# A change to a kernel

A Trainium2 kernel in Tile for eight cores. Each change is traced through the code before it is run; then its result is given, and at the end why.

## The inputs

From the reference program:

~~~python
kernel_name = 'mk_adj_preln_d4_adj_r2_753952'
~~~

The reference program's inputs, by name, type and shape, before any split over the cores:

~~~text
x: bfloat16 [1354, 256]
adj: bfloat16 [1354, 1354]
L0_gnn_Wq: bfloat16 [256, 256]
L0_gnn_bq: bfloat16 [256]
L0_gnn_Wk: bfloat16 [256, 256]
L0_gnn_bk: bfloat16 [256]
L0_gnn_Wv: bfloat16 [256, 256]
L0_gnn_bv: bfloat16 [256]
L1_gnn_W_sa: bfloat16 [256, 256]
L1_gnn_a_sa: bfloat16 [1, 512]
L1_gnn_W_gcnb: bfloat16 [256, 256]
L1_gnn_b_gcnb: bfloat16 [256]
L1_gnn_Wa: bfloat16 [1, 512]
L1_gnn_ba: bfloat16 [1]
L1_gnn_Wb: bfloat16 [1, 512]
L1_gnn_bb: bfloat16 [1]
L2_gnn_W: bfloat16 [256, 256]
L2_gnn_b: bfloat16 [256]
L3_gnn_W: bfloat16 [256, 256]
L3_gnn_U: bfloat16 [256, 256]
~~~

## The kernel

This version passes the check below. Parts that the changes do not touch are left out, as marked.

~~~python
import numpy as np
import ml_dtypes
import concourse.bass as bass
from concourse import mybir
BF = mybir.dt.bfloat16
F32 = mybir.dt.float32
AF = mybir.ActivationFunctionType
OP = mybir.AluOpType
AX = mybir.AxisListType
N, D, NC = 1354, 256, 8
Q = 170
NT = (96, 74)
WT = (96, 80)
NCH = (6, 5)
C0 = (0, 6)
C = 11
BIG = 1.0e30
VW = 258
BANKS = ((0, 3), (3, 3), (6, 3), (9, 2))
TBANKS = (((0, 5), (5, 5), (10, 1)), ((0, 6), (6, 5)))
ALL = [list(range(NC))]
def input_shard_spec():
    return {}
# ... lines 24 to 37 left out
def kernel(tc, ins, outs):
    with tc.manual_schedule():
        _body(tc, ins, outs)
def _body(tc, ins, outs):
# ... lines 42 to 50 left out
    def within(v, lo, hi):
        return nc.s_assert_within(v, lo, hi, skip_runtime_bounds_check_because=why)
# ... lines 53 to 55 left out
    with tc.sbuf_pool(name="sb", bufs=1) as sb, tc.psum_pool(name="ps", bufs=1) as ps:
        def S(shape, dt, name):
            return sb.tile(shape, dt, name=name)
        def bank(name, dt=F32):
            return ps.tile([128, 512 if dt == F32 else 1024], dt, name=name, tag="st", bufs=5)
        def small(name, dt=F32):
            return ps.tile([128, 512 if dt == F32 else 1024], dt, name=name, tag="sm", bufs=3)
# ... lines 63 to 66 left out
        W = {}
        def wtile(nm):
            W[nm] = S([128, 2, D], BF, nm + "_s")
        def loadw(nm, eng):
            if nm not in W:
                wtile(nm)
            eng.dma_start(out=W[nm][:], in_=ins[nm][:, :].rearrange("(k p) f -> p k f", p=128))
        def loadr(nm, n, eng):
            W[nm] = S([1, n], BF, nm + "_s")
            src = ins[nm]
            src = src[:].unsqueeze(0) if len(src.shape) == 1 else src[:, :]
            eng.dma_start(out=W[nm][:], in_=src)
# ... lines 79 to 84 left out
        warm_act = S([1, 2], F32, "warm_act")
        act.activation(warm_act[:, 0:1], warm_src[0:1, 0:1], AF.Exp)
        def warm(n, cols=512):
            w = small("warm")
            for _ in range(n):
                pe.matmul(w[:, 0:cols], warm_src[:, 0:128], warm_src[:, 0:cols], start=True, stop=True)
        loadw("L0_gnn_Wv", act)
        ident = S([128, 128], BF, "ident")
        onesb = S([128, 176], BF, "onesb")
        mhalf = S([128, 2], F32, "mhalf")
        pool.memset(onesb[:], 1.0)
        pool.affine_select(ident[:], onesb[:, 0:128], pattern=[[-1, 128]], compare_op=OP.is_equal,
                           fill=0.0, base=0, channel_multiplier=1)
        pool.memset(mhalf[:], -0.5)
        onesf = S([1, 1], F32, "onesf")
        pool.memset(onesf[:], 1.0)
        ident2 = S([128, 128], BF, "ident2")
        dve.tensor_scalar(ident2[:], ident[:], 2.0, None, OP.mult)
        adjn = S([96, 2, NC * Q], BF, "adjn")
        pool.memset(adjn[:, :, N:NC * Q], 0.0)
        adj = ins["adj"]
        sp.dma_start(out=adjn[0:96, 0, 0:N], in_=adj[bass.ds(row0, 96), :])
# ... lines 107 to 116 left out
        pid16 = S([128, 1], F32, "pid16")
        sp.dma_start(out=pid16[:], in_=pid_d[bass.ds(sp.snap(pid * 128), 128), :])
        hn = [S([96, 2, D], BF, f"hn{i}") for i in range(4)]
        yn = S([96, 2, D], BF, "yn")
        ht = {i: S([128, 2, 176], BF, f"ht{i}") for i in (0, 1, 3)}
        gh = [[S([128, NCH[t], VW if i in (0, 3) else D], BF, f"gh{i}{t}") for t in range(2)] for i in range(4)]
        vn = {i: S([96, 2, D], BF, f"vn{i}") for i in (0, 3)}
        gt0 = [S([128, 2, NC, WT[t]], BF, f"gta{t}") for t in range(2)]
        gt3 = [S([128, 2, NC, WT[t]], BF, f"gtd{t}") for t in range(2)]
        go = [S([NT[t], NC, D], BF, f"go{t}") for t in range(2)]
        vn1 = S([96, 2, VW], BF, "vn1")
        gv1 = [S([128, NCH[t], VW], BF, f"gv1{t}") for t in range(2)]
        srn = S([96, 2], F32, "srn")
        gsr = [S([128, NCH[t], 1], F32, f"gsr{t}") for t in range(2)]
        er = S([96, 2], F32, "er")
        dr = S([96, 2], F32, "dr")
        adjb = [S([96, 2, NC, WT[t]], BF, f"adjb{t}") for t in range(2)]
        pool.memset(ht[0][:, :, Q:176], 0.0)
        for t in range(2):
            pool.memset(adjb[1][:, t, :, 74:80], 0.0)
        pool.memset(hn[0][64:96, 1, :], 0.0)
        pool.memset(vn[0][64:96, 1, :], 0.0)
        for t in range(2):
            pool.memset(gh[0][t][:, :, D:VW], 1.0)
        warm(6)
        shared = [g[:, :, 0:D] for gg in gh for g in gg] + [g[:] for g in gt0 + gt3 + go] + [g[:] for g in gv1 + gsr]
        with tc.collective(replica_groups=ALL, sems=16, shared_outs=shared) as cc:
            sem = list(cc.sems)
            nsem = [0]
            def send(dst, src, pattern, acquire, **sizes):
                s = sem[nsem[0]]
                nsem[0] += 1
                kw = {"sizes": sizes} if sizes else {}
                inc = cc.remote_dma_broadcast_einops(dst, src, remote_sem=s, repeat=pattern, **kw)
                return (s, inc, acquire)
            def send_all(calls):
                s = sem[nsem[0]]
                total, acquires = 0, []
                for f in calls:
                    i0 = nsem[0]
                    _, inc, acq = f()
                    nsem[0] = i0
                    total += inc
                    acquires += acq
                nsem[0] += 1
                return [(s, total, acquires)]
            def arrive(*tokens):
                for s, inc, acquire in tokens:
                    cc.wait_inc(s, inc, acquire=acquire)
            def send_rows(g, h, t):
                w = WT[t]
                return send(g[t][:, :, 0:D], h[0:w, t, :], "R (a c) f -> S (R a) c f", [g[t][:, :, 0:D]], a=16, c=NCH[t])
            def send_t(g, h, t):
                return send(g[t][:], h[:, :, t * 96:t * 96 + WT[t]], "R p k f -> S p k R f", [g[t][:]])
            def key_t(g, k, c):
                t = 0 if c < 6 else 1
                return g[t][:, k].rearrange("p r f -> p (r f)")[:, c - C0[t]::NCH[t]]
            def key_n(g, c):
                t = 0 if c < 6 else 1
                return g[t][:, c - C0[t]]
            ln = {}
            def layernorm(i, src, pre, post, mid=None):
                st, mv, ve, rs, xc = [], [], [], [], []
                ln[i] = (xc, rs)
                for t in range(2):
                    st.append(S([96, 6], F32, f"st{i}{t}"))
                    mv.append(S([96, 2], F32, f"mv{i}{t}"))
                    ve.append(S([96, 1], F32, f"ve{i}{t}"))
                    rs.append(S([96, 1], F32, f"rs{i}{t}"))
                    xc.append(S([96, D], F32, f"xc{i}{t}"))
                def stats(t):
                    dve.bn_stats(st[t][0:NT[t]], src[0:NT[t], t, :])
                def rstd(t):
                    n = NT[t]
                    dve.bn_aggr(mv[t][0:n], st[t][0:n])
                    dve.tensor_scalar(ve[t][0:n], mv[t][0:n, 1:2], 1e-5, None, OP.add)
                    pool.tensor_tensor(rs[t][0:n], ve[t][0:n], mhalf[0:n, 0:1], OP.pow)
                def center(t):
                    n = NT[t]
                    dve.tensor_scalar(xc[t][0:n], src[0:n, t, :], mv[t][0:n, 0:1], 0.0, OP.subtract, OP.max)
                pre(0)
                stats(0)
                rstd(0)
                center(0)
                pre(1)
                stats(1)
                act.mul(hn[i][0:96, 0, :], xc[0][:], rs[0][:])
                send0 = post(0)
                rstd(1)
                if send0:
                    send0()
                center(1)
                if mid:
                    mid()
                dve.tensor_scalar(hn[i][0:74, 1, :], xc[1][0:74], rs[1][0:74], None, OP.mult)
                send1 = post(1)
                if send1:
                    send1()
            def transpose_own(i, t, eng):
                n = NT[t]
                pt = small(f"pt{i}{t}", BF)
                v = pt[:, 0:192].rearrange("p (k f) -> p k f", k=2)
                for k in range(2):
                    pe.transpose(v[:, k, 0:n], hn[i][0:n, t, k * 128:k * 128 + 128], ident[0:n, 0:n])
                dst = ht[i][:, :, t * 96:t * 96 + n]
                if eng is act:
                    act.copy(dst, v[:, :, 0:n])
                else:
                    dve.tensor_copy(dst, v[:, :, 0:n])
            def col_of(row_ap, n, p, off):
                for j in range(n):
                    pe.matmul(p[:, off + j:off + j + 1], row_ap[:, j * 128:(j + 1) * 128], onesb[0:1, 0:1],
                              start=True, stop=True, skip_group_check=True)
            def transpose_w(w, dst, tag, late=False):
                p = small(tag, BF)
                v = p[:, 0:512].rearrange("p (k f) -> p k f", k=2)
                for dk in range(2):
                    for ek in range(2):
                        pe.transpose(v[:, dk, ek * 128:ek * 128 + 128], w[:, ek, dk * 128:dk * 128 + 128], ident[:])
                if late:
                    return lambda: act.copy(dst[:], v)
                act.copy(dst[:], v)
            def matw(lw, rw, dst, scale, tag):
                p = bank(tag)
                v = p[:].rearrange("p (k f) -> p k f", k=2)
                for dk in range(2):
                    for ek in range(2):
                        pe.matmul(v[:, dk, :], lw[:, ek, dk * 128:dk * 128 + 128], rw[:, ek, :],
                                  start=(dk == 0 and ek == 0), stop=(dk == 1 and ek == 1), skip_group_check=True)
                act.mul(dst[:], v, scale)
            def queries(m, hT, t, tag, eng, bias=None):
                n = NT[t]
                p = small(f"{tag}p{t}")
# ... lines 250 to 264 left out
            def values(i, w, t, p):
                n = NT[t]
                for k in range(2):
                    pe.matmul(p[0:n, t * D:t * D + D], ht[i][:, k, t * 96:t * 96 + n], w[:, k, :],
                              start=(t == 0 and k == 0), stop=(k == 1), skip_group_check=True)
            def values_out(i, t, p, eng):
                n = NT[t]
                (act.copy if eng is act else dve.tensor_copy)(vn[i][0:n, t, :], p[0:n, t * D:t * D + D])
# ... lines 273 to 279 left out
            def adj_blocks(t):
                n = NT[t]
                v = adjn[0:n, t, :].rearrange("p (r f) -> p r f", r=NC)
                dve.tensor_copy(adjb[0][0:n, t], v[:, :, 0:96])
                dve.tensor_copy(adjb[1][0:n, t, :, 0:74], v[:, :, 96:Q])
            adjp = [bank(f"adjp{b}", BF) for b in range(4)]
            def adj_tr(b, t):
                c_, nch = BANKS[b]
                n = NT[t]
                for j in range(nch):
                    kt = 0 if c_ + j < 6 else 1
                    src = adjb[kt][0:n, t].rearrange("p r f -> p (r f)")[:, c_ + j - C0[kt]::NCH[kt]]
                    pe.transpose(adjp[b][:, j * Q + t * 96:j * Q + t * 96 + n], src, ident[0:n, 0:n])
            def adj_evac(b, eng):
                c_, nch = BANKS[b]
                d = adjt[:, c_:c_ + nch, :]
                s = adjp[b][:, 0:nch * Q].rearrange("p (c f) -> p c f", f=Q)
                (act.copy if eng is act else dve.tensor_copy)(d, s)
# ... lines 298 to 311 left out
            def mid0():
                adj_blocks(0)
                adj_tr(0, 0)
                adj_tr(1, 0)
                warm(1, 256)
            wv_out = transpose_w(W["L0_gnn_Wv"], wvT, "wvp", True)
            warm(2)
            layernorm(0, xt, lambda t: None, post0, mid0)
            adj_blocks(1)
            act.mul(c0[:], c0p[:, 0:2], 1.0 / 16.0)
# ... lines 322 to 328 left out
            adj_evac(2, dve)
            g0.append(queries(m0, ht[0], 1, "g0", act, c0))
            vp0 = small("vp0")
            for t in range(2):
                values(0, wvT, t, vp0)
            adj_evac(3, act)
            for t in range(2):
                values_out(0, t, vp0, act)
            e_h0 = send_all([lambda t=t: send_rows(gh[0], vn[0], t) for t in range(2)])
            late = ("L1_gnn_W_gcnb", "L3_gnn_W", "L3_gnn_U")
            for nm in late:
                wtile(nm)
                pool.memset(W[nm][:, 0, 0:1], 0.0)
            adjc = S([128, 11, 176], BF, "adjc")
            pool.memset(adjc[:, :, 0:6], 0.0)
            pool.memset(adjc[:, :, 170:176], 1.0)
            pool.memset(adjc[:, 10, :], 0.0)
            diagt = S([128, C, Q], BF, "diagt")
            pool.memset(diagt[:, 0, 0:1], 0.0)
            pool.memset(wcol[:, :, 0:1], 0.0)
            for j, nm in enumerate(("L1_gnn_a_sa", "L1_gnn_Wa", "L1_gnn_Wb")):
                sp.dma_start(out=wcol[:, j, :], in_=ins[nm][:, :].rearrange("o (j p) -> p (o j)", p=128))
            for nm in late:
                loadw(nm, sp)
            loadr("L1_gnn_b_gcnb", D, sp)
            loadr("L2_gnn_b", D, sp)
            sp.dma_start(out=diagt[:], in_=diag_d[:, :, :])
            o7 = sp.snap((pid // 7) * 6)
            dst0 = within(sp.snap(6 - o7), 0, 6)
            colv = adj[:, bass.ds(within(sp.snap(row0 - o7), 0, 1184), Q)]
            sp.dma_start(out=adjc[:, 0:10, bass.ds(dst0, Q)],
                         in_=colv[0:1280, :].rearrange("(c p) i -> p c i", p=128))
            sp.dma_start(out=adjc[0:74, 10, bass.ds(dst0, Q)], in_=colv[1280:1354, :])
            for h in (hn[1], hn[2], vn[3]):
                pool.memset(h[64:96, 1, :], 0.0)
            pool.memset(yn[64:96, 1, :], 0.0)
            pool.memset(ht[3][:, :, Q:176], 0.0)
            pool.memset(vn1[64:96, 1, :], 0.0)
            pool.memset(vn1[:, :, D + 1:VW], 0.0)
            pool.memset(srn[:], 0.0)
            def view(tile, t, nch):
                return tile[:, 0:nch * NT[t]].rearrange("p (c f) -> p c f", f=NT[t])
            def open_bank(tag, t, b, lhs, rhs, pads=False):
                c_, nch = TBANKS[t][b]
                n = NT[t]
                st = bank(f"{tag}{t}{b}")
                v = view(st, t, nch)
                pads = pads and c_ + nch > 6
                if pads:
                    pe.matmul(v, ident[:], padc[:, c_:c_ + nch].unsqueeze(2).to_broadcast([128, nch, n]),
                              start=True, stop=False, skip_group_check=True)
                pe.matmul(v, lhs[:], rhs[:, c_:c_ + nch, t * 96:t * 96 + n], start=not pads, stop=False, skip_group_check=True)
                return v
            def softmax(i, s, g, gt):
                pm = [S([128, 2, NT[t]], BF, f"pm{i}{t}") for t in range(2)]
                nm = [S([NT[t], 1], BF, f"nm{i}{t}") for t in range(2)]
                et = [S([128, C, NT[t]], BF, f"et{i}{t}") for t in range(2)]
                def dots(t, b, j0=0, j1=9):
                    c_, nch = TBANKS[t][b]
                    for j in range(j0, min(j1, nch)):
                        for k in range(2):
                            pe.matmul(s[t][b][:, j, :], key_t(gt, k, c_ + j), g[t][:, k, :],
                                      start=False, stop=(j == nch - 1 and k == 1), skip_group_check=True)
                def top(t, b):
                    dve.tensor_reduce(pm[t][:, b, :], s[t][b].rearrange("p c f -> p f c"), AX.X, OP.max)
                def fold():
                    dve.tensor_tensor(pm[0][:, 0, :], s[0][2][:, 0, :], pm[0][:, 0, :], OP.max)
                def flip(t):
                    p = small(f"mt{i}{t}", BF)
                    for b in range(2):
                        pe.transpose(p[0:NT[t], b * 128:b * 128 + 128], pm[t][:, b, :], ident[:])
                    return p
                def neg(t, p):
                    dve.tensor_reduce(nm[t][:], p[0:NT[t], 0:256], AX.X, OP.max, negate=True)
                def sub(t):
                    n = NT[t]
                    for b, (c_, nch) in enumerate(TBANKS[t]):
                        pe.matmul(s[t][b], nm[t][:].to_broadcast([n, 128]),
                                  ident[0:n, 0:n].unsqueeze(1).to_broadcast([n, nch, n]),
                                  start=False, stop=True, skip_group_check=True)
                def exp(t):
                    for b, (c_, nch) in enumerate(TBANKS[t]):
                        act.activation(et[t][:, c_:c_ + nch, :], s[t][b], AF.Exp)
                return et, dots, top, fold, flip, neg, sub, exp
            def rowsum(tag, et, t):
                p = small(tag)
                for c in range(C):
                    pe.matmul(p[0:NT[t], 0:1], et[:, c, :], onesb[:, 0:1], start=(c == 0), stop=(c == C - 1), skip_group_check=True)
                return p
            def gather(p, g, w, chunks, n, q0=0):
                v = p[:, 0:2 * n].rearrange("p (k f) -> p k f", k=2)
                for c in chunks:
                    for k in range(2):
                        pe.matmul(v[:, k, :], key_n(g, c)[:, k * 128:k * 128 + 128], w[:, c, q0:q0 + n],
                                  start=(c == 0 and k == 0), stop=(c == C - 1), skip_group_check=True)
                return v
            def evac(v, n, name, eng):
                u = S([128, 2, n], BF, name)
                (act.copy if eng is act else dve.tensor_copy)(u[:], v)
                return u
            def attend(p, et, g, t, width, chunks=range(C)):
                n = NT[t]
                for c in chunks:
                    pe.matmul(p[0:n, 0:width], et[t][:, c, :], key_n(g, c)[:, 0:width],
                              start=(c == 0), stop=(c == C - 1), skip_group_check=True)
            def attend_t(tag, p, et, g, den, eng):
                n = NT[1]
                v = gather(small(f"{tag}p"), g, et[1], range(C), n)
                dp = rowsum(f"{tag}d", den[1], 1)
                u = evac(v, n, tag, eng)
                for k in range(2):
                    pe.matmul(p[0:n, k * 128:k * 128 + 128], u[:, k, :], ident[:], start=(k == 0), stop=(k == 1), skip_group_check=True)
                return dp[0:n, 0:1]
            def project(p, u, w, t, start=True):
                n = NT[t]
                for k in range(2):
                    pe.matmul(p[0:n, 0:D], u[:, k, :], w[:, k, :], start=(start and k == 0), stop=(k == 1), skip_group_check=True)
            def open0(t, b):
                s0[t][b] = open_bank("s0", t, b, ident2, adjt, True)
# ... lines 448 to 502 left out
            for m in range(2):
                for k in range(2):
                    pe.matmul(wp[:, D + m:D + m + 1], wsT[:, k, m * 128:m * 128 + 128], wcol[:, 0, k:k + 1],
                              start=(k == 0), stop=(k == 1), skip_group_check=True)
            den0[1] = attend_t("u01", o0[1], et0, gh[0], et0, act)
            act.mul(whl[:, 0, :], wp[:, D:D + 2], 0.99)
            act.mul(wrb[:], wp[0:96, 0:D], -0.99)
# ... lines 510 to 512 left out
            def pre1(t):
                n = NT[t]
                dve.reciprocal(rd0[0:n, t:t + 1], den0[t])
                if t == 1:
                    dot_r(0)
                dve.scalar_tensor_tensor(x1[0:n, t, :], o0[t][0:n, 0:D], rd0[0:n, t:t + 1], xb[0:n, t, :], OP.mult, OP.add)
                if t == 1:
                    dve.scalar_tensor_tensor(whl[:, 1, :], wp[:, D:D + 2], 0.99, whl[:, 0, :], OP.mult, OP.subtract)
            def key_score(t):
                n = NT[t]
                dve.tensor_tensor(srn[0:n, t:t + 1], dr[0:n, t:t + 1], ln[1][1][t][0:n], OP.mult)
            def scaled_values(t):
                n = NT[t]
                act.activation(er[0:96, t:t + 1], srn[0:96, t:t + 1], AF.Exp, scale=1.0 / 99.0)
                p = small(f"vp1{t}")
                for k in range(2):
                    pe.matmul(p[0:n, 0:D], ht[1][:, k, t * 96:t * 96 + n], W["L1_gnn_W_sa"][:, k, :], start=(k == 0), stop=(k == 1))
                act.mul(vn1[0:n, t, 0:D], p[0:n, 0:D], er[0:n, t:t + 1])
            def post1(t):
                if t == 0:
                    key_score(0)
                    act.copy(cnt[0:1, 0, 0:Q], cnt_p[0:1, 0:Q])
                    e_h1.append(send_rows(gh[1], hn[1], t))
                    transpose_own(1, t, act)
                    slope(t)
                    scaled_values(t)
            slb = bank("slb")
            def slope(t):
                n = NT[t]
                for hl in range(2):
                    for k in range(2):
                        pe.matmul(slb[:, t * 96:t * 96 + n], whl[:, hl, k:k + 1].to_broadcast([128, 128]), ht[1][:, k, t * 96:t * 96 + n],
                                  start=(hl == 0 and k == 0), stop=(hl == 1 and k == 1), skip_group_check=True)
            dot_s = S([96, D], F32, "dot_s")
            def dot_r(t):
                n = NT[t]
                dve.scalar_tensor_tensor(dot_s[0:n, :], ln[1][0][t][0:n], 1.0, wrb[0:n, :], OP.mult, OP.mult, accum_out=dr[0:n, t:t + 1])
            cnt_p = small("cntp")
            for c in range(C):
                pe.matmul(cnt_p[0:1, 0:Q], onesb[:, 0:1], at[:, c, :], start=(c == 0), stop=(c == C - 1), skip_group_check=True)
            cnt = S([1, 2, 176], F32, "cnt")
            pool.memset(cnt[:], 1.0)
            b2f = S([1, D], F32, "b2f")
            pool.tensor_copy(b2f[:], W["L2_gnn_b"][:])
            pb = [bank("pb0"), small("pb1")]
            for t in range(2):
                n = NT[t]
                pe.matmul(pb[t][0:n, 0:D], onesb[0:1, 0:n], W["L1_gnn_b_gcnb"][:, :], start=True, stop=False, skip_group_check=True)
            warm(1)
            e_s = []
            def mid1():
                dot_r(1)
                key_score(1)
                e_s.extend(send_all([lambda t=t: send(gsr[t][:], srn[0:WT[t], t:t + 1], "R (a c) f -> S (R a) c f", [gsr[t][:]], a=16, c=NCH[t])
                                     for t in range(2)]))
            layernorm(1, x1, pre1, post1, mid1)
            e_h1.append(send_rows(gh[1], hn[1], 1))
            tt_p = bank("ttp")
            arrive(e_h1[0])
            gather(tt_p, gh[1], adjt, range(0, 1), Q)
            transpose_own(1, 1, act)
            gather(tt_p, gh[1], adjt, range(1, 3), Q)
            slope(1)
            scaled_values(1)
            pool.tensor_copy(vn1[:, :, D], er[:])
            e_v1 = [send(gv1[t][:], vn1[0:WT[t], t, :], "R (a c) f -> S (R a) c f", [gv1[t][:]], a=16, c=NCH[t]) for t in range(2)]
            x1h = S([96, 2, D], F32, "x1h")
            for t in range(2):
                n = NT[t]
                pool.tensor_scalar(x1h[0:n, t, :], x1[0:n, t, :], 0.5, None, OP.add)
            gather(tt_p, gh[1], adjt, range(3, 6), Q)
            arrive(e_h1[1])
            ttv = gather(tt_p, gh[1], adjt, range(6, C), Q)
            wk = S([128, C, Q], F32, "wk")
            et1 = S([128, C, Q], BF, "et1")
            gth = S([96, 4], F32, "gth")
            el = S([96, 2], F32, "el")
            def span(x, t, b):
                c_, nch = TBANKS[t][b]
                return x[t][:, c_:c_ + nch, :]
            arrive(*e_s)
            pa = [bank("pa0"), bank("pa1")]
            def attend1(t, chunks):
                n = NT[t]
                for c in chunks:
                    pe.matmul(pa[t][0:n, 0:D + 1], et1[:, c, t * 96:t * 96 + n], key_n(gv1, c)[:, 0:D + 1],
                              start=(c == 0), stop=(c == C - 1), skip_group_check=True)
            def branch_b(t):
                n = NT[t]
                for k in range(2):
                    pe.matmul(pb[t][0:n, 0:D], tt[:, k, t * 96:t * 96 + n], W["L1_gnn_W_gcnb"][:, k, :],
                              start=False, stop=(k == 1), skip_group_check=True)
            def scores1(b):
                c_, nch = BANKS[b]
                for c in range(c_, c_ + nch):
                    kt = 0 if c < 6 else 1
                    dve.scalar_tensor_tensor(wk[:, c, :], slb[:, 0:Q], gsr[kt][:, c - C0[kt], :], m1[:, c, :], OP.subtract, OP.max)
            def exp1(b):
                c_, nch = BANKS[b]
                act.activation(et1[:, c_:c_ + nch, :], wk[:, c_:c_ + nch, :], AF.Exp, scale=-1.0)
            for b in range(4):
                scores1(b)
            ac = S([128, 11, 176], BF, "ac")
            dve.tensor_scalar(ac[:], adjc[:], 0.0, None, OP.not_equal)
            s3 = S([128, C, Q], BF, "s3")
            def s3_bank(b):
                c_, nch = BANKS[b]
                dve.scalar_tensor_tensor(s3[:, c_:c_ + nch, :], diagt[:, c_:c_ + nch, :], pid16[:, 0:1],
                                         adjt[:, c_:c_ + nch, :], OP.is_equal, OP.add)
            s3_bank(0)
            exp1(0)
            tt = evac(ttv, Q, "tts", act)
            exp1(1)
            gate_p = small("gatep")
            for t in range(2):
                n = NT[t]
                for k in range(2):
                    pe.matmul(gate_p[0:n, t * 4 + 2:t * 4 + 3], ht[1][:, k, t * 96:t * 96 + n], whl[:, 0, k:k + 1],
                              start=(t == 0 and k == 0), stop=(k == 1), skip_group_check=True)
                pe.matmul(gate_p[0:n, t * 4:t * 4 + 2], onesb[0:1, 0:n], gb_r[:], start=False, stop=False, skip_group_check=True)
                for k in range(2):
                    pe.matmul(gate_p[0:n, t * 4:t * 4 + 2], ht[1][:, k, t * 96:t * 96 + n], wg[:, 2 + k, :],
                              start=False, stop=False, skip_group_check=True)
            for t in range(2):
                n = NT[t]
                for k in range(2):
                    pe.matmul(gate_p[0:n, t * 4:t * 4 + 2], tt[:, k, t * 96:t * 96 + n], wg[:, k, :],
                              start=False, stop=(k == 1), skip_group_check=True)
            arrive(e_v1[0])
            attend1(0, range(0, 6))
            branch_b(0)
            branch_b(1)
            attend1(1, range(0, 6))
            exp1(2)
            exp1(3)
            for t in range(2):
                n = NT[t]
                dve.tensor_scalar(gth[0:n, 2 * t:2 * t + 1], gate_p[0:n, 4 * t:4 * t + 1], -60.0, None, OP.max)
                act.activation(gth[0:n, 2 * t + 1:2 * t + 2], gate_p[0:n, 4 * t + 1:4 * t + 2], AF.Tanh, scale=0.5)
                act.activation(el[0:n, t:t + 1], gate_p[0:n, 4 * t + 2:4 * t + 3], AF.Exp, scale=1.0 / 99.0)
            for t in range(2):
                n = NT[t]
                act.activation(gth[0:n, 2 * t:2 * t + 1], gth[0:n, 2 * t:2 * t + 1], AF.Exp, scale=-1.0)
            for t in range(2):
                n = NT[t]
                dve.tensor_scalar(gth[0:n, 2 * t + 1:2 * t + 2], gth[0:n, 2 * t + 1:2 * t + 2], 0.5, 0.5, OP.mult, OP.add)
            for t in range(2):
                n = NT[t]
                dve.tensor_scalar(el[0:n, t:t + 1], el[0:n, t:t + 1], 1e-5, None, OP.mult)
                dve.tensor_scalar(gth[0:n, 2 * t:2 * t + 1], gth[0:n, 2 * t:2 * t + 1], 1.0, None, OP.add)
            yb = S([96, 2, D], F32, "yb")
            y1 = S([96, 2, D], F32, "y1")
            th = [S([96, D], F32, f"th{t}") for t in range(2)]
            x2 = S([96, 2, D], F32, "x2")
            ca = S([96, 2], F32, "ca")
            def y_b(t):
                n = NT[t]
                dve.tensor_scalar(yb[0:n, t, :], pb[t][0:n, 0:D], gth[0:n, 2 * t + 1:2 * t + 2], None, OP.mult)
            def scale_a(t, pa):
                n = NT[t]
                dve.tensor_scalar(ca[0:n, t:t + 1], pa[0:n, D:D + 1], el[0:n, t:t + 1], gth[0:n, 2 * t:2 * t + 1], OP.add, OP.mult)
                dve.reciprocal(ca[0:n, t:t + 1], ca[0:n, t:t + 1])
            def y_a(t, pa):
                n = NT[t]
                dve.scalar_tensor_tensor(y1[0:n, t, :], pa[0:n, 0:D], ca[0:n, t:t + 1], yb[0:n, t, :], OP.mult, OP.add)
                act.activation(th[t][0:n, :], y1[0:n, t, :], AF.Tanh, scale=0.5)
            arrive(e_v1[1])
            attend1(0, range(6, C))
            attend1(1, range(6, C))
            for t in range(2):
                y_b(t)
            for t in range(2):
                scale_a(t, pa[t])
                y_a(t, pa[t])
            def pre2(t):
                n = NT[t]
                dve.scalar_tensor_tensor(x2[0:n, t, :], th[t][0:n, :], 0.5, x1h[0:n, t, :], OP.mult, OP.add)
            def post2(t):
                e_h2.append(send_rows(gh[2], hn[2], t))
            deg_p = bank("degp")
            for c in range(11):
                pe.matmul(deg_p[0:1, 0:Q], onesb[:, 0:1], ac[:, c, 6:176], start=(c == 0), stop=(c == 10), skip_group_check=True)
            act.copy(cnt[0:1, 1, 0:Q], deg_p[0:1, 0:Q])
            w3T = S([128, 2, D], BF, "w3T")
            transpose_w(W["L3_gnn_W"], w3T, "w3p")
            warm(2)
            deg4 = small("deg4")
            for t in range(2):
                n = NT[t]
                pe.matmul(deg4[0:n, t:t + 1], cnt[0:1, 1, t * 96:t * 96 + n], onesf[:], start=True, stop=True, skip_group_check=True)
            warm(2)
            layernorm(2, x2, pre2, post2)
            rdeg = S([96, 2], F32, "rdeg")
            for t in range(2):
                dve.reciprocal(rdeg[0:NT[t], t:t + 1], deg4[0:NT[t], t:t + 1])
            for b in range(1, 4):
                s3_bank(b)
            nb3 = S([128, C, Q], BF, "nb3")
            dve.tensor_scalar(nb3[:], s3[:], 0.0, -BIG, OP.is_le, OP.mult)
            t1T = S([128, 2, D], BF, "t1T")
            matw(W["L3_gnn_U"], w3T, t1T, 1.0, "t1p")
            o2 = [bank("o20"), bank("o21")]
            for t in range(2):
                pe.matmul(o2[t][0:NT[t], 0:D], cnt[0:1, 0, t * 96:t * 96 + NT[t]], b2f[:], start=True, stop=False, skip_group_check=True)
            m3 = S([128, 2, D], BF, "m3")
            matw(t1T, w3T, m3, 1.0, "m3p")
            u2p = [small("u2p0"), small("u2p1")]
            arrive(e_h2[0])
            for t in range(2):
                gather(u2p[t], gh[2], at, range(0, 6), NT[t], t * 96)
            arrive(e_h2[1])
            u2v = [gather(u2p[t], gh[2], at, range(6, C), NT[t], t * 96) for t in range(2)]
            u2 = [evac(u2v[0], 96, "u20", act), evac(u2v[1], 74, "u21", dve)]
            for t in range(2):
                project(o2[t], u2[t], W["L2_gnn_W"], t, False)
            x3 = S([96, 2, D], F32, "x3")
            def pre3(t):
                n = NT[t]
                dve.scalar_tensor_tensor(x3[0:n, t, :], o2[t][0:n, 0:D], rdeg[0:n, t:t + 1], x2[0:n, t, :], OP.mult, OP.add)
            g3 = []
            def post3(t):
                transpose_own(3, t, act)
                if t == 0:
                    s3b[1].append(open_bank("s3", 1, 1, ident, nb3))
                    warm(1, 256)
                else:
                    warm(2, 256)
                g3.append(queries(m3, ht[3], t, "g3", act if t == 0 else dve))
                if t == 0:
                    warm(1)
                return lambda: e_t3.append(send_t(gt3, ht[3], t))
            s3b = [[open_bank("s3", 0, b, ident, nb3) for b in range(3)], [open_bank("s3", 1, 0, ident, nb3)]]
            warm(5)
            layernorm(3, x3, pre3, post3)
            vp3 = small("vp3")
            for t in range(2):
                values(3, W["L3_gnn_W"], t, vp3)
            for t in range(2):
                values_out(3, t, vp3, act)
            e_h3 = send_all([lambda t=t: send_rows(gh[3], vn[3], t) for t in range(2)])
            et3, dots, top, fold, flip, neg, sub, exp = softmax(3, s3b, g3, gt3)
            arrive(e_t3[0])
            dots(0, 0)
            top(0, 0)
            dots(1, 0)
            top(1, 0)
            arrive(e_t3[1])
            dots(0, 2)
            fold()
# ... lines 762 to 776 left out
            for t in range(2):
                for b, (c_, nch) in enumerate(TBANKS[t]):
                    dve.tensor_tensor(span(es3, t, b), span(et3, t, b), s3[:, c_:c_ + nch, t * 96:t * 96 + NT[t]], OP.mult)
            arrive(*e_h3)
# ... lines 781 to 799 left out
~~~

## The check

Each version is built for the chip and then run in the instruction-level simulator with its race detector on. The run must end, and the outputs must be finite and agree with the reference within bounds. A version can fail by a data race, a semaphore race, a deadlock, NaN or inf, wrong values, a read of memory that it has not written, or a refusal by the build. The simulator fills memory that was never written with NaN and refuses most reads of bytes that still belong to an earlier tile. Tile gives a tile its slot at its first write; tiles of one tag take their slots in the order in which the code first writes them, while other ready work may be reordered; a deadlock over slots is found when the kernel is built.

## Change 1, to the kernel above

~~~diff
--- before.py
+++ after.py
@@ -129,6 +129,8 @@
         srn = S([96, 2], F32, "srn")
         gsr = [S([128, NCH[t], 1], F32, f"gsr{t}") for t in range(2)]
         er = S([96, 2], F32, "er")
+        rs2 = S([96, 2], F32, "rs2")
+        gr2 = [S([128, NCH[t], 1], F32, f"gr2{t}") for t in range(2)]
         dr = S([96, 2], F32, "dr")
         adjb = [S([96, 2, NC, WT[t]], BF, f"adjb{t}") for t in range(2)]
         pool.memset(ht[0][:, :, Q:176], 0.0)
@@ -139,7 +141,7 @@
         for t in range(2):
             pool.memset(gh[0][t][:, :, D:VW], 1.0)
         warm(6)
-        shared = [g[:, :, 0:D] for gg in gh for g in gg] + [g[:] for g in gt0 + gt3 + go] + [g[:] for g in gv1 + gsr]
+        shared = [g[:, :, 0:D] for gg in gh for g in gg] + [g[:] for g in gt0 + gt3 + go] + [g[:] for g in gv1 + gsr + gr2]
         with tc.collective(replica_groups=ALL, sems=16, shared_outs=shared) as cc:
             sem = list(cc.sems)
             nsem = [0]
@@ -366,6 +368,7 @@
             pool.memset(vn1[64:96, 1, :], 0.0)
             pool.memset(vn1[:, :, D + 1:VW], 0.0)
             pool.memset(srn[:], 0.0)
+            pool.memset(rs2[:], 0.0)
             def view(tile, t, nch):
                 return tile[:, 0:nch * NT[t]].rearrange("p (c f) -> p c f", f=NT[t])
             def open_bank(tag, t, b, lhs, rhs, pads=False):
@@ -554,10 +557,11 @@
             pool.memset(cnt[:], 1.0)
             b2f = S([1, D], F32, "b2f")
             pool.tensor_copy(b2f[:], W["L2_gnn_b"][:])
-            pb = [bank("pb0"), small("pb1")]
-            for t in range(2):
-                n = NT[t]
-                pe.matmul(pb[t][0:n, 0:D], onesb[0:1, 0:n], W["L1_gnn_b_gcnb"][:, :], start=True, stop=False, skip_group_check=True)
+            pbb = bank("pb")
+            pb = [pbb[:, 0:D], pbb[:, D:2 * D]]
+            for t in range(2):
+                n = NT[t]
+                pe.matmul(pb[t][0:n, :], onesb[0:1, 0:n], W["L1_gnn_b_gcnb"][:, :], start=(t == 0), stop=False, skip_group_check=True)
             warm(1)
             e_s = []
             def mid1():
@@ -570,7 +574,7 @@
             tt_p = bank("ttp")
             arrive(e_h1[0])
             gather(tt_p, gh[1], adjt, range(0, 1), Q)
-            transpose_own(1, 1, act)
+            transpose_own(1, 1, dve)
             gather(tt_p, gh[1], adjt, range(1, 3), Q)
             slope(1)
             scaled_values(1)
@@ -585,8 +589,6 @@
             ttv = gather(tt_p, gh[1], adjt, range(6, C), Q)
             wk = S([128, C, Q], F32, "wk")
             et1 = S([128, C, Q], BF, "et1")
-            gth = S([96, 4], F32, "gth")
-            el = S([96, 2], F32, "el")
             def span(x, t, b):
                 c_, nch = TBANKS[t][b]
                 return x[t][:, c_:c_ + nch, :]
@@ -600,95 +602,131 @@
             def branch_b(t):
                 n = NT[t]
                 for k in range(2):
-                    pe.matmul(pb[t][0:n, 0:D], tt[:, k, t * 96:t * 96 + n], W["L1_gnn_W_gcnb"][:, k, :],
+                    pe.matmul(pb[t][0:n, :], tt[:, k, t * 96:t * 96 + n], W["L1_gnn_W_gcnb"][:, k, :],
                               start=False, stop=(k == 1), skip_group_check=True)
             def scores1(b):
                 c_, nch = BANKS[b]
                 for c in range(c_, c_ + nch):
                     kt = 0 if c < 6 else 1
                     dve.scalar_tensor_tensor(wk[:, c, :], slb[:, 0:Q], gsr[kt][:, c - C0[kt], :], m1[:, c, :], OP.subtract, OP.max)
-            def exp1(b):
-                c_, nch = BANKS[b]
-                act.activation(et1[:, c_:c_ + nch, :], wk[:, c_:c_ + nch, :], AF.Exp, scale=-1.0)
-            for b in range(4):
-                scores1(b)
-            ac = S([128, 11, 176], BF, "ac")
-            dve.tensor_scalar(ac[:], adjc[:], 0.0, None, OP.not_equal)
             s3 = S([128, C, Q], BF, "s3")
             def s3_bank(b):
                 c_, nch = BANKS[b]
                 dve.scalar_tensor_tensor(s3[:, c_:c_ + nch, :], diagt[:, c_:c_ + nch, :], pid16[:, 0:1],
                                          adjt[:, c_:c_ + nch, :], OP.is_equal, OP.add)
-            s3_bank(0)
-            exp1(0)
-            tt = evac(ttv, Q, "tts", act)
-            exp1(1)
+            def exp1(b):
+                c_, nch = BANKS[b]
+                act.activation(et1[:, c_:c_ + nch, :], wk[:, c_:c_ + nch, :], AF.Exp, scale=-1.0)
+            def rank_one(t, chunks):
+                n = NT[t]
+                for c in chunks:
+                    for k in range(2):
+                        pe.matmul(u1v[:, k, :], key_n(gv1, c)[:, k * 128:k * 128 + 128], et1[:, c, 96:Q],
+                                  start=(c == 0 and k == 0), stop=(c == C - 1), skip_group_check=True)
+                    pe.matmul(gate_p[0:n, 16:17], et1[:, c, 96:Q], key_n(gv1, c)[:, D:D + 1],
+                              start=False, stop=(c == C - 1), skip_group_check=True)
+            gth = S([96, 4], F32, "gth")
+            el = S([96, 2], F32, "el")
             gate_p = small("gatep")
-            for t in range(2):
-                n = NT[t]
-                for k in range(2):
-                    pe.matmul(gate_p[0:n, t * 4 + 2:t * 4 + 3], ht[1][:, k, t * 96:t * 96 + n], whl[:, 0, k:k + 1],
-                              start=(t == 0 and k == 0), stop=(k == 1), skip_group_check=True)
-                pe.matmul(gate_p[0:n, t * 4:t * 4 + 2], onesb[0:1, 0:n], gb_r[:], start=False, stop=False, skip_group_check=True)
-                for k in range(2):
-                    pe.matmul(gate_p[0:n, t * 4:t * 4 + 2], ht[1][:, k, t * 96:t * 96 + n], wg[:, 2 + k, :],
-                              start=False, stop=False, skip_group_check=True)
-            for t in range(2):
-                n = NT[t]
-                for k in range(2):
-                    pe.matmul(gate_p[0:n, t * 4:t * 4 + 2], tt[:, k, t * 96:t * 96 + n], wg[:, k, :],
-                              start=False, stop=(k == 1), skip_group_check=True)
-            arrive(e_v1[0])
-            attend1(0, range(0, 6))
-            branch_b(0)
-            branch_b(1)
-            attend1(1, range(0, 6))
-            exp1(2)
-            exp1(3)
-            for t in range(2):
-                n = NT[t]
-                dve.tensor_scalar(gth[0:n, 2 * t:2 * t + 1], gate_p[0:n, 4 * t:4 * t + 1], -60.0, None, OP.max)
-                act.activation(gth[0:n, 2 * t + 1:2 * t + 2], gate_p[0:n, 4 * t + 1:4 * t + 2], AF.Tanh, scale=0.5)
-                act.activation(el[0:n, t:t + 1], gate_p[0:n, 4 * t + 2:4 * t + 3], AF.Exp, scale=1.0 / 99.0)
-            for t in range(2):
-                n = NT[t]
-                act.activation(gth[0:n, 2 * t:2 * t + 1], gth[0:n, 2 * t:2 * t + 1], AF.Exp, scale=-1.0)
-            for t in range(2):
-                n = NT[t]
-                dve.tensor_scalar(gth[0:n, 2 * t + 1:2 * t + 2], gth[0:n, 2 * t + 1:2 * t + 2], 0.5, 0.5, OP.mult, OP.add)
-            for t in range(2):
-                n = NT[t]
-                dve.tensor_scalar(el[0:n, t:t + 1], el[0:n, t:t + 1], 1e-5, None, OP.mult)
-                dve.tensor_scalar(gth[0:n, 2 * t:2 * t + 1], gth[0:n, 2 * t:2 * t + 1], 1.0, None, OP.add)
+            u1p = small("u1p")
+            u1v = u1p[:, 0:148].rearrange("p (k f) -> p k f", k=2)
             yb = S([96, 2, D], F32, "yb")
             y1 = S([96, 2, D], F32, "y1")
             th = [S([96, D], F32, f"th{t}") for t in range(2)]
             x2 = S([96, 2, D], F32, "x2")
             ca = S([96, 2], F32, "ca")
+            def gates_own(t):
+                n = NT[t]
+                for k in range(2):
+                    pe.matmul(gate_p[0:n, t * 4 + 2:t * 4 + 3], ht[1][:, k, t * 96:t * 96 + n], whl[:, 0, k:k + 1],
+                              start=(t == 0 and k == 0), stop=(k == 1), skip_group_check=True)
+                pe.matmul(gate_p[0:n, t * 4:t * 4 + 2], onesb[0:1, 0:n], gb_r[:], start=False, stop=False, skip_group_check=True)
+                for k in range(2):
+                    pe.matmul(gate_p[0:n, t * 4:t * 4 + 2], ht[1][:, k, t * 96:t * 96 + n], wg[:, 2 + k, :],
+                              start=False, stop=False, skip_group_check=True)
+            def gates_sum(t):
+                n = NT[t]
+                for k in range(2):
+                    pe.matmul(gate_p[0:n, t * 4:t * 4 + 2], tt[:, k, t * 96:t * 96 + n], wg[:, k, :],
+                              start=False, stop=(k == 1), skip_group_check=True)
             def y_b(t):
                 n = NT[t]
-                dve.tensor_scalar(yb[0:n, t, :], pb[t][0:n, 0:D], gth[0:n, 2 * t + 1:2 * t + 2], None, OP.mult)
-            def scale_a(t, pa):
-                n = NT[t]
-                dve.tensor_scalar(ca[0:n, t:t + 1], pa[0:n, D:D + 1], el[0:n, t:t + 1], gth[0:n, 2 * t:2 * t + 1], OP.add, OP.mult)
+                dve.tensor_scalar(yb[0:n, t, :], pb[t][0:n, :], gth[0:n, 2 * t + 1:2 * t + 2], None, OP.mult)
+            def scale_a(t, den):
+                n = NT[t]
+                dve.tensor_scalar(ca[0:n, t:t + 1], den, el[0:n, t:t + 1], gth[0:n, 2 * t:2 * t + 1], OP.add, OP.mult)
                 dve.reciprocal(ca[0:n, t:t + 1], ca[0:n, t:t + 1])
-            def y_a(t, pa):
-                n = NT[t]
-                dve.scalar_tensor_tensor(y1[0:n, t, :], pa[0:n, 0:D], ca[0:n, t:t + 1], yb[0:n, t, :], OP.mult, OP.add)
+            def y_a(t):
+                n = NT[t]
+                dve.scalar_tensor_tensor(y1[0:n, t, :], pa[t][0:n, 0:D], ca[0:n, t:t + 1], yb[0:n, t, :], OP.mult, OP.add)
                 act.activation(th[t][0:n, :], y1[0:n, t, :], AF.Tanh, scale=0.5)
+            for t in range(2):
+                gates_own(t)
+            exp1(0)
+            tt = evac(ttv, Q, "tts", act)
+            exp1(1)
+            arrive(e_v1[0])
+            attend1(0, range(0, 3))
+            for t in range(2):
+                gates_sum(t)
+            branch_b(0)
+            attend1(0, range(3, 6))
+            branch_b(1)
+            rank_one(1, range(0, 6))
+            scores1(0)
+            scores1(1)
+            scores1(2)
+            for t in range(2):
+                n = NT[t]
+                dve.tensor_scalar(gth[0:n, 2 * t:2 * t + 1], gate_p[0:n, 4 * t:4 * t + 1], -60.0, None, OP.max)
+            exp1(2)
+            for t in range(2):
+                n = NT[t]
+                act.activation(gth[0:n, 2 * t + 1:2 * t + 2], gate_p[0:n, 4 * t + 1:4 * t + 2], AF.Tanh, scale=0.5)
+                act.activation(el[0:n, t:t + 1], gate_p[0:n, 4 * t + 2:4 * t + 3], AF.Exp, scale=1.0 / 99.0)
+                act.activation(gth[0:n, 2 * t:2 * t + 1], gth[0:n, 2 * t:2 * t + 1], AF.Exp, scale=-1.0)
+            scores1(3)
+            exp1(3)
+            for t in range(2):
+                n = NT[t]
+                dve.tensor_scalar(gth[0:n, 2 * t + 1:2 * t + 2], gth[0:n, 2 * t + 1:2 * t + 2], 0.5, 0.5, OP.mult, OP.add)
+                dve.tensor_scalar(el[0:n, t:t + 1], el[0:n, t:t + 1], 1e-5, None, OP.mult)
+                dve.tensor_scalar(gth[0:n, 2 * t:2 * t + 1], gth[0:n, 2 * t:2 * t + 1], 1.0, None, OP.add)
             arrive(e_v1[1])
             attend1(0, range(6, C))
-            attend1(1, range(6, C))
+            rank_one(1, range(6, C))
             for t in range(2):
                 y_b(t)
-            for t in range(2):
-                scale_a(t, pa[t])
-                y_a(t, pa[t])
-            def pre2(t):
+            scale_a(0, pa[0][0:96, D:D + 1])
+            y_a(0)
+            u1 = evac(u1v, 74, "u1", act)
+            for k in range(2):
+                pe.matmul(pa[1][0:74, k * 128:k * 128 + 128], u1[:, k, :], ident[:], start=(k == 0), stop=(k == 1), skip_group_check=True)
+            scale_a(1, gate_p[0:74, 16:17])
+            st2, mv2, ve2 = [[S([96, w], F32, f"{nm}2{t}") for t in range(2)] for nm, w in (("st", 6), ("mv", 2), ("ve", 1))]
+            def x2_of(t):
                 n = NT[t]
                 dve.scalar_tensor_tensor(x2[0:n, t, :], th[t][0:n, :], 0.5, x1h[0:n, t, :], OP.mult, OP.add)
-            def post2(t):
-                e_h2.append(send_rows(gh[2], hn[2], t))
+            def stats2(t):
+                dve.bn_stats(st2[t][0:NT[t]], x2[0:NT[t], t, :])
+            def rows2(t):
+                n, w = NT[t], WT[t]
+                dve.bn_aggr(mv2[t][0:n], st2[t][0:n])
+                dve.tensor_scalar(hn[2][0:n, t, :], x2[0:n, t, :], mv2[t][0:n, 0:1], 0.0, OP.subtract, OP.max)
+                dve.tensor_scalar(ve2[t][0:n], mv2[t][0:n, 1:2], 1e-5, None, OP.add)
+                def scales():
+                    pool.tensor_tensor(rs2[0:n, t:t + 1], ve2[t][0:n], mhalf[0:n, 0:1], OP.pow)
+                    return send(gr2[t][:], rs2[0:w, t:t + 1], "R (a c) f -> S (R a) c f", [gr2[t][:]], a=16, c=NCH[t])
+                e_h2.extend(send_all([lambda: send_rows(gh[2], hn[2], t), scales]))
+            x2_of(0)
+            y_a(1)
+            stats2(0)
+            rows2(0)
+            x2_of(1)
+            stats2(1)
+            rows2(1)
+            ac = S([128, 11, 176], BF, "ac")
+            dve.tensor_scalar(ac[:], adjc[:], 0.0, None, OP.not_equal)
             deg_p = bank("degp")
             for c in range(11):
                 pe.matmul(deg_p[0:1, 0:Q], onesb[:, 0:1], ac[:, c, 6:176], start=(c == 0), stop=(c == 10), skip_group_check=True)
@@ -701,14 +739,9 @@
                 n = NT[t]
                 pe.matmul(deg4[0:n, t:t + 1], cnt[0:1, 1, t * 96:t * 96 + n], onesf[:], start=True, stop=True, skip_group_check=True)
             warm(2)
-            layernorm(2, x2, pre2, post2)
             rdeg = S([96, 2], F32, "rdeg")
             for t in range(2):
                 dve.reciprocal(rdeg[0:NT[t], t:t + 1], deg4[0:NT[t], t:t + 1])
-            for b in range(1, 4):
-                s3_bank(b)
-            nb3 = S([128, C, Q], BF, "nb3")
-            dve.tensor_scalar(nb3[:], s3[:], 0.0, -BIG, OP.is_le, OP.mult)
             t1T = S([128, 2, D], BF, "t1T")
             matw(W["L3_gnn_U"], w3T, t1T, 1.0, "t1p")
             o2 = [bank("o20"), bank("o21")]
@@ -717,12 +750,19 @@
             m3 = S([128, 2, D], BF, "m3")
             matw(t1T, w3T, m3, 1.0, "m3p")
             u2p = [small("u2p0"), small("u2p1")]
-            arrive(e_h2[0])
-            for t in range(2):
-                gather(u2p[t], gh[2], at, range(0, 6), NT[t], t * 96)
-            arrive(e_h2[1])
-            u2v = [gather(u2p[t], gh[2], at, range(6, C), NT[t], t * 96) for t in range(2)]
-            u2 = [evac(u2v[0], 96, "u20", act), evac(u2v[1], 74, "u21", dve)]
+            ats = S([128, C, Q], BF, "ats")
+            u2v = [None, None]
+            for kt, chunks in enumerate((range(0, 6), range(6, C))):
+                arrive(e_h2[kt])
+                for c in chunks:
+                    dve.tensor_scalar(ats[:, c, :], at[:, c, :], gr2[kt][:, c - C0[kt], :], None, OP.mult)
+                    for t in range(2):
+                        u2v[t] = gather(u2p[t], gh[2], ats, range(c, c + 1), NT[t], t * 96)
+            for b in range(4):
+                s3_bank(b)
+            nb3 = S([128, C, Q], BF, "nb3")
+            dve.tensor_scalar(nb3[:], s3[:], 0.0, -BIG, OP.is_le, OP.mult)
+            u2 = [evac(u2v[0], 96, "u20", act), evac(u2v[1], 74, "u21", act)]
             for t in range(2):
                 project(o2[t], u2[t], W["L2_gnn_W"], t, False)
             x3 = S([96, 2, D], F32, "x3")
~~~

### Trace

1. The diff, hunk by hunk.
   - New SBUF tiles `rs2` [96,2] F32 and `gr2[t]` [128,NCH[t],1] F32; `gr2` joins `shared`; `rs2` is memset to 0.
   - `pb0` (tag st) and `pb1` (tag sm) become one bank `pbb`, columns 0:256 and 256:512.
   - `transpose_own(1, 1, ...)` moves its copy from act to dve.
   - `gth` and `el` move down. The loop `for b in range(4): scores1(b)`, the `ac` compare and `s3_bank(0)` leave their old place.
   - New `rank_one`, `u1p` (tag sm), `gate_p` column 16, and a new order of exp1, attend1 and scores1.
   - `layernorm(2, ...)` is replaced by `x2_of`, `stats2`, `rows2`; row scales travel in `gr2`.
   - Layer 2 gathers use `ats`, which is `at` scaled per key; `s3_bank` and `nb3` move after those gathers; `u21` is evacuated on act.

2. `rs2` and `gr2`: are all sent bytes written? `pool.memset(rs2[:], 0.0)` covers 96x2. `scales` writes rows 0:n and sends rows 0:w, so for t=1 it writes 0:74 and sends 0:80; rows 74:80 hold the memset zero. Shape: 80 rows = 16x5 and 96 = 16x6, matching NCH. `arrive(e_h2[kt])` waits for the total of both sends with both acquires, because `send_all` sums `inc` and joins `acquires`. `e_h2.extend` puts one token per t, so `e_h2[0]` and `e_h2[1]` exist. One semaphore per `rows2` call equals the old one per `post2` call, so the count of 16 is not touched.

3. One bank for `pb`: does the second group lose its bits? t=0 runs with `start=True` on partitions 0:96, which clears quadrants 0 to 2 of the whole 2 KiB bank. t=1 runs `start=False` on 0:74, the same quadrants, columns 256:512, whose bits are clear, so it overwrites. The Trainium skill's PSUM page gives just this idiom: first_mm only on the first matmul in a bank and quadrant, with disjoint columns. Later `branch_b` calls use `start=False` and add. Sound.

4. Tag counts. In st: `pb`, `slb`, `ttp`, `pa0`, `pa1` are five tiles for five slots, where the old code had the same five with `pb0`. `degp` then needs a freed slot; `ttp` ends at `evac(ttv, ...)`, which precedes it in the code. In sm: `gatep` and `u1p` live together, leaving one slot, and nothing else of that tag is first written until `w3p`, after `u1` is evacuated and `scale_a(1)` has read `gate_p`. Then `deg4` lives beside a `warm` tile, and `u2p0`, `u2p1` come after `rdeg` has read `deg4`. No cycle shows in the printed lines.

5. `rank_one` bits: for c=0, k=0 `start=True` clears `u1p`; k=1 writes columns 74:148 with clear bits. `gate_p[0:74, 16:17]` uses `start=False`; `gates_own(0)` came first with `start=True` on 96 partitions, clearing column 16 too. c=0 overwrites, c=1..10 add. `gate_p` is read by dve (`gth` max) between the two `rank_one` halves; Tile orders same-bank accesses of two engines. Then `pa[1][0:74]` gets `start` at k=0, and k=1 overwrites columns 128:256 with clear bits. This is u1 transposed back by `ident`, the form `attend_t` uses.

6. `ats`: `at[:, c, :]` times `gr2[kt][:, c - C0[kt], :]`, a [128,1] fp32 pointer scalar in SBUF, legal on VectorE. For c=0 `gather(..., range(0, 1), ...)` gives start; c=10 gives stop for both t. The scale commutes with the sum because rs is positive and multiplies whole key rows; `hn[2]` holds max(x-mean, 0) without rs. Pad rows of `hn[2]` are zeroed by the earlier memset of 64:96.

7. Now the moved scores. `wk` is declared by `wk = S([128, C, Q], F32, "wk")`, and `scores1(b)` is its only writer in the printed code: `dve.scalar_tensor_tensor(wk[:, c, :], ...)`. `exp1(b)` reads `wk[:, c_:c_ + nch, :]`. The removed block was `for b in range(4): scores1(b)`, ahead of `exp1(0)`. Question: does something else fill banks 0 and 1 of `wk` before `exp1(0)` and `exp1(1)`?

   New order, by hand: `gates_own(0)`, `gates_own(1)`, `exp1(0)`, `tt` evacuation, `exp1(1)`, `arrive(e_v1[0])`, `attend1(0, range(0, 3))`, `gates_sum`, `branch_b(0)`, `attend1(0, range(3, 6))`, `branch_b(1)`, `rank_one(1, range(0, 6))`, and only then `scores1(0)`, `scores1(1)`, `scores1(2)`.

   `exp1(0)` has BANKS[0] = (0, 3): it reads `wk[:, 0:3, :]`, 3x170 fp32 per partition. No earlier line writes them. `exp1(1)` reads `wk[:, 3:6, :]`, also unwritten. `scores1(0)` and `scores1(1)` come afterwards, and no later `exp1(0)` or `exp1(1)` uses them. Between the declaration and `exp1(0)` every line is printed: `span`, `arrive(*e_s)`, `pa`, function definitions, tile declarations, `gates_own`. None writes `wk`.

8. Could the scheduler put `scores1(0)` first? Dependencies follow the code's order, so a write after a read in the code waits for that read; moving it ahead would break that edge. On any schedule `exp1(0)` therefore reads bytes with no writer. Chunks 6:9 and 9:11 are in order: `scores1(2)` before `exp1(2)`, `scores1(3)` before `exp1(3)`.

9. What follows from the read: the memory was never written, or belongs to an earlier tile, since `wk` has no slot before its first write. If the run went on, NaN would pass through Exp into `et1`, `pa` and the outputs; the refused read is met first.

10. Remaining places. `s3_bank` for all four b now precedes `nb3`, which precedes `open_bank("s3", ...)`. `ac` is written before `degp` reads it. `x2_of(0)` reads `th[0]`, written by `y_a(0)`, and `x2_of(1)` follows `y_a(1)`. `st2`, `mv2`, `ve2` are distinct tiles, each written before its read.

11. Weighing: only the `wk` order fails, and it is certain on every schedule: the activation in `exp1(0)` takes chunks 0 to 2 that nothing has filled. The forecast is a refused read of unwritten memory; NaN in an output ranks second, a build refusal of a read before the tile has a slot third.

Verdict before the run: it reads memory that it has not written, or goes out of bounds (chance of passing: 3 in 100).

### Result

The version read memory that it had not written, or went out of bounds.

~~~text
concourse.bass_interp.WorkerFailure: Worker process crashed during simulation: 1 (exit code 1), 2 (exit code 1), 5 (exit code 1), 8 (exit code 1)
Worker 1 raised RuntimeError: Attempt to read data for sbuf tensor wk_650 (id: 118) accessed memory that's uninitialized
(The other workers' errors are in this exception's `raised`, and on stderr.)
~~~

## Trying a fix

Step 7 found this fault. The tile in the message, `wk_650`, is the step's `wk`: `exp1(0)` reads chunks 0 to 2 and `exp1(1)` chunks 3 to 5 before any `scores1`. The repair must put `scores1(0)` and `scores1(1)` ahead of both; banks 2 and 3 are ordered already.

~~~diff
--- before.py
+++ after.py
@@ -663,4 +663,6 @@
             for t in range(2):
                 gates_own(t)
+            scores1(0)
+            scores1(1)
             exp1(0)
             tt = evac(ttv, Q, "tts", act)
@@ -674,6 +676,4 @@
             branch_b(1)
             rank_one(1, range(0, 6))
-            scores1(0)
-            scores1(1)
             scores1(2)
             for t in range(2):
~~~

Both activations now follow the writers of their banks, and `scores1` reads `slb`, `gsr` and `m1`, which are ready at the new place. No tile, slot or semaphore is added. What remains is a second fault that the early refusal hid: the shared `pbb` bank, the `gate_p` column 16, or the values of layer 2 with `ats`. The printed lines show none, so a pass is likely. Chance of passing: 88 in 100.

The patched version passed the check.

The run confirms that with `scores1(0)` and `scores1(1)` ahead of `exp1(0)` the whole check passes; the patched version was not run on a chip. The patch cures the fault, since both banks of `wk` are now written before they are read. It gives up only the late place of those two calls; `scores1(2)` and `scores1(3)` stay where the change put them, and no other printed place needs mending.

## Why change 1 failed

The rule is the check's own: the simulator refuses most reads of memory that was never written, this activation's among them. That a later write cannot serve an earlier read comes from the code's order, from which Tile tracks dependencies. Before the change, the loop `for b in range(4): scores1(b)` stood ahead of every `exp1` call and protected these reads. A chip would be harmed too (not run): the exponentials of six of the eleven chunks would come from whatever bytes `wk` held.

The trace in hindsight. The right cause was reached in step 7; step 8 ruled out a rescue by reordering.

Step 4 is right that nothing else of the `sm` tag is first written until `w3p`: in the code order no `small` or `warm` call stands between `u1p` and `w3p`. Step 2 is loose where it says that `arrive(e_h2[kt])` waits: the call only declares the count, and the later accesses of the acquired buffers wait for it. Step 6 gives one reason too many: a factor per key row can be moved into `ats` whatever its sign, because the sum is linear. Neither point changes a conclusion.

The patched version, which differs from the failing one only in the place of two calls, settles the doubts of steps 3, 4, 5 and 6 for the simulator. Step 4 rests partly on left-out code for tile lifetimes.

To carry over. When a change reorders calls of small helper functions, list for each tile the writer and reader of every slice in the new code order, and check that each slice, here each bank of `wk`, is written before its first read.
